# A change to a kernel

A Trainium2 kernel in raw Bass for eight cores. Each change is traced through the code before it is run; then its result is given, and at the end why.

## The inputs

From the reference program:

~~~python
kernel_name = 'mk_conv_seq_d1_conv_nchw512_aa349c'
_drawn_inputs = setup_inputs
def setup_inputs(seed: int = 0):
    np.random.seed(seed)
    _w = jnp.asarray
    def _rec_inputs():
        import jax
        import jax.numpy as jnp
        _gk = jax.random.key(seed)
        x = -0.000125 + 0.9999 * jax.random.normal(jax.random.fold_in(_gk, 1), (4, 512, 128, 128), jnp.float32)
        return x
    x = _rec_inputs()
    def _L0_conv_setup():
        import jax, jax.numpy as jnp
        import numpy as np
        DIM = 512
        NB = 8
        BS = DIM // NB
        MODES = (64, 33)
        LAM = 0.01
        B, H, W = (4, 128, 128)
        def _complex_linear(zr, zi, wr, wi, br, bi):
            yr = jnp.einsum('bhwni,nij->bhwnj', zr, wr) - jnp.einsum('bhwni,nij->bhwnj', zi, wi) + br
            yi = jnp.einsum('bhwni,nij->bhwnj', zr, wi) + jnp.einsum('bhwni,nij->bhwnj', zi, wr) + bi
            return (yr, yi)
        def _softshrink(y, lam):
            return jnp.sign(y) * jnp.maximum(jnp.abs(y) - lam, 0.0)
        key = jax.random.key(seed)
        ks = jax.random.split(key, 10)
        f32 = jnp.float32
        return {'x': jax.random.normal(ks[0], (B, DIM, H, W), dtype=f32), 'w1_real': jax.random.normal(ks[1], (NB, BS, BS), dtype=f32) * 0.02, 'w1_imag': jax.random.normal(ks[2], (NB, BS, BS), dtype=f32) * 0.02, 'b1_real': jax.random.normal(ks[3], (NB, BS), dtype=f32) * 0.02, 'b1_imag': jax.random.normal(ks[4], (NB, BS), dtype=f32) * 0.02, 'w2_real': jax.random.normal(ks[5], (NB, BS, BS), dtype=f32) * 0.02, 'w2_imag': jax.random.normal(ks[6], (NB, BS, BS), dtype=f32) * 0.02, 'b2_real': jax.random.normal(ks[7], (NB, BS), dtype=f32) * 0.02, 'b2_imag': jax.random.normal(ks[8], (NB, BS), dtype=f32) * 0.02, 'fuse_w': jax.random.normal(ks[9], (DIM, DIM), dtype=f32) * 0.02}
    _L0_conv_all = _L0_conv_setup()
    _L0_conv_in = {k: v for k, v in _L0_conv_all.items() if k in ('w1_real', 'w1_imag', 'b1_real', 'b1_imag', 'w2_real', 'w2_imag', 'b2_real', 'b2_imag', 'fuse_w', )}
    del _L0_conv_all
    return {
        "x": x,
        "L0_conv_w1_real": _L0_conv_in["w1_real"],
        "L0_conv_w1_imag": _L0_conv_in["w1_imag"],
        "L0_conv_b1_real": _L0_conv_in["b1_real"],
        "L0_conv_b1_imag": _L0_conv_in["b1_imag"],
        "L0_conv_w2_real": _L0_conv_in["w2_real"],
        "L0_conv_w2_imag": _L0_conv_in["w2_imag"],
        "L0_conv_b2_real": _L0_conv_in["b2_real"],
        "L0_conv_b2_imag": _L0_conv_in["b2_imag"],
        "L0_conv_fuse_w": _L0_conv_in["fuse_w"],
    }
def setup_inputs(seed=0):
    import zlib
    import numpy as np
    out = dict(_drawn_inputs(seed))
    spreads = {}
    factors = {'L0_conv_w1_real': 8.0,
     'L0_conv_w1_imag': 8.0,
     'L0_conv_b1_real': 8.0,
     'L0_conv_b1_imag': 8.0,
     'L0_conv_w2_real': 8.0,
     'L0_conv_w2_imag': 8.0,
     'L0_conv_b2_real': 8.0,
     'L0_conv_b2_imag': 8.0}
    for name, (base, spread) in spreads.items():
        noise = np.random.default_rng([zlib.crc32(name.encode()), seed]).standard_normal(out[name].shape)
        drawn = base * np.exp(spread * noise) if base else spread * noise
        out[name] = jnp.asarray(drawn.astype(out[name].dtype))
    for name, factor in factors.items():
        out[name] = (out[name] * factor).astype(out[name].dtype)
    return out
~~~

## The kernel

This version passes the check below.

~~~python
from contextlib import ExitStack
import concourse.bass as bass
from concourse import mybir
B, C, H, W = 4, 512, 128, 128
NB, BS = 8, 64
KH, KW = 64, 33
LAM = 0.01
P = 128
CORES = 8
CB = C // P
HO = H * B // CORES
R2 = 2 * KW
SN = R2
NCONST = R2 + 5 * P
FIRST = CB - 1
XC = 16
XB = 4
X_CHUNKS = P // XC
S1_C = 8
S1_JOBS = P // S1_C
S2_JOBS = (KW + 7) // 8
LN = 352
L_JOBS = KH * KW // LN
T_JOBS = 5
KN = KW - 1
I1_KW = 4
I1_JOBS = KN // (2 * I1_KW)
EB = 4
MLP_ORDER = (("s2", 0), ("s2", 1), ("l1", 0), ("s2", 2), ("l1", 1), ("l2", 0), ("s2", 3),
             ("l1", 2), ("s2", 4), ("l2", 1), ("l1", 3), ("l2", 2), ("l1", 4), ("l2", 3), ("l1", 5),
             ("t", 0), ("t", 1), ("l2", 4), ("l2", 5))
I2_BEFORE = (("l1", 2), ("l2", 2), ("l2", 3))
ETB = 3
TH = 4
TP = TH * W
TILES = HO // TH
AHEAD = [(0, k) for k in range(FIRST)] + [(1, 0), (1, 1), (0, CB - 1), (1, 2)]
PIECES = AHEAD + [(m, k) for m in range(TILES) for k in range(CB) if (m, k) not in AHEAD]
TURN = {piece: n for n, piece in enumerate(PIECES)}
def forward_jobs():
    last = CB - 1
    jobs = [("s1", j, 0) for j in range(S1_JOBS)]
    def last_rows_back(cb):
        return [("i1", 3, cb), ("i0", 0, cb)]
    for cb in range(CB):
        next_s1 = iter([("s1", j, cb + 1) for j in range(S1_JOBS)] if cb < last else [])
        def some_s1(n=1):
            return [job for _, job in zip(range(n), next_s1)]
        for stage, j in MLP_ORDER:
            if cb == last and (stage, j) in I2_BEFORE:
                jobs.append(("i2", I2_BEFORE.index((stage, j)), cb))
            if (stage, j) == ("s2", 0) or stage in ("l1", "l2"):
                jobs += some_s1()
            jobs.append((stage, j, cb))
            if cb == last and (stage, j) == ("s2", 0):
                jobs += last_rows_back(cb - 1)
        if cb < last:
            jobs += [("i1", 0, cb)] + some_s1() + [("i1", 1, cb), ("t", 2, cb), ("t", 3, cb), ("t", 4, cb)]
            jobs += some_s1(S1_JOBS) + [("i1", 2, cb)] + (last_rows_back(cb) if cb < last - 1 else [])
        else:
            jobs += [("i1", 0, cb), ("i1", 1, cb), ("t", 2, cb), ("t", 3, cb), ("t", 4, cb), ("i1", 2, cb)] + last_rows_back(cb)
            jobs += [("mix", 0, cb)] + [("i2", j, cb) for j in range(FIRST, len(AHEAD))] + [("mix", 1, cb)]
    return jobs
def slots():
    free, slot_of, before, user = [0, 1, 2, 3], [], [], {}
    for n, (stage, _, _) in enumerate(JOBS):
        slot = free.pop(0)
        if stage != "mix":
            free.append(slot)
        slot_of.append(slot)
        before.append(user.get(slot))
        user[slot] = n
    return slot_of, before, free
JOBS = forward_jobs()
SLOT, BEFORE, I2_SLOTS = slots()
DONE = {job: n + 1 for n, job in enumerate(JOBS)}
def spectral_mix(nc, xw, xp, mlp, bias, fuse_t, const, out, spill):
    fp32 = mybir.dt.float32
    fp32r = mybir.dt.float32r
    ALU = mybir.AluOpType
    ACT = mybir.ActivationFunctionType
    spill_store = spill.rearrange("k h (r m) c -> k (h r) m c", r=2)
    spill_load = spill.rearrange("k h m c -> k m h c")
    with ExitStack() as ctx:
        def sb(name, shape, dt=fp32):
            return ctx.enter_context(nc.sbuf_tensor(name, shape, dt))
        def sem(name):
            return ctx.enter_context(nc.semaphore(name))
        cst = sb("cst", [P, NCONST])
        f_w = cst[:, 0:SN]
        f_hr, f_hi, g_h, g_w, ident = [cst[:, R2 + P * n:R2 + P * (n + 1)] for n in range(5)]
        g_parts = sb("g_parts", [P, 2, W], fp32r)
        fuse_raw = sb("fuse_raw", [P, CB, C])
        fuse_hi = sb("fuse_hi", [P, CB, C], fp32r)
        fuse_lo = sb("fuse_lo", [P, CB, C], fp32r)
        mlp_w = sb("mlp_w", [P, 2, 4, P])
        mlp_b = sb("mlp_b", [P, 4])
        shrink_b = sb("shrink_b", [P, 2, 2])
        zero = sb("zero", [P, 4, BS])
        xbuf = sb("xbuf", [P, XB, XC * H])
        xc = xbuf[:, :, :].rearrange("p n (c h) -> p n c h", h=H)
        xt = xbuf[:, :, :].rearrange("p n (k q) -> p n k q", k=CB)
        modes = sb("modes", [P, 2, KW * KH])
        modes_k = modes[:, :, :].rearrange("p g (m k) -> p g m k", k=KH)
        shrunk = sb("shrunk", [P, 2, 2, 2, LN])
        with nc.sbuf_tensor("V", [P, KW, P], fp32) as V:
            pass
        sb("V_first", [P, KW * P - 4 * LN])
        hid = sb("hid", [P, 2, 2, LN])
        E_hi = sb("E_hi", [P, EB, 2 * I1_KW, P], fp32r)
        E_lo = sb("E_lo", [P, EB, 2 * I1_KW, P], fp32r)
        e0 = sb("e0", [P, CB, HO])
        with nc.sbuf_tensor("Bw", [P, 2, R2, P], fp32) as Bw:
            pass
        et, u_hi, u_lo = [], [], []
        for m in range(2):
            et.append(sb(f"et{m}", [P, TH, C], fp32r))
        u_hi.append(sb("u_hi0", [P, CB, TP], fp32r))
        u_lo.append(sb("u_lo0", [P, CB, TP], fp32r))
        sb("Bw_rest0", [P, P * R2 - 2 * (TH * C + CB * TP)])
        et.append(sb("et2", [P, TH, C], fp32r))
        u_hi.append(sb("u_hi1", [P, CB, TP], fp32r))
        u_lo.append(sb("u_lo1", [P, CB, TP], fp32r))
        ot_even = sb("ot_even", [P, CB, TP])
        sb("Bw_rest1", [P, P * R2 - TH * C - 3 * CB * TP])
        modes_flat = modes[:, :, :].rearrange("p g n -> p (g n)")
        u_odd, ot_odd = [modes_flat[:, n * CB * TP:(n + 1) * CB * TP].rearrange("p (k q) -> p k q", q=TP) for n in range(2)]
        u = [fuse_raw[:, :, :], u_odd]
        ot = [ot_even[:, :, :], ot_odd]
        ps = ctx.enter_context(nc.psum_tensor("ps", [P, 8, 512], fp32))
        def bank(n, half):
            return ps[:, 2 * SLOT[n] + half, :]
        def s1_out(n, half):
            return bank(n, half)[:, 0:4 * SN].rearrange("p (c m) -> p m c", m=SN)[:, 0:R2, :]
        def slot(n, p0):
            return ps[p0:p0 + 64, 2 * SLOT[n]:2 * SLOT[n] + 2, :].rearrange("p a n -> p (a n)")
        def i2_out(m, k):
            turn = TURN[m, k]
            slot = SLOT[JOBS.index(("i2", turn, CB - 1))] if turn < len(AHEAD) else I2_SLOTS[(turn - len(AHEAD)) % 2]
            return ps[:, 2 * slot:2 * slot + 2, :].rearrange("p a n -> p (a n)").rearrange("p (h g w) -> p h g w", g=2, w=W)
        def mix_out(o):
            return bank(JOBS.index(("mix", o // 2, CB - 1)), o % 2)
        f_w_in, const_in, g_hi_ready, g_ready = sem("f_w_in"), sem("const_in"), sem("g_hi_ready"), sem("g_ready")
        fuse_in, fuse_hi_ready, fuse_lo_ready = sem("fuse_in"), sem("fuse_hi_ready"), sem("fuse_lo_ready")
        zeroed, w_in, b_in, wneg_ready = sem("zeroed"), sem("w_in"), sem("b_in"), sem("wneg_ready")
        negb_ready, shrink_b_ready = sem("negb_ready"), sem("shrink_b_ready")
        x_first_in = sem("x_first_in")
        x_in = [sem(f"x_in{n}") for n in range(XB)]
        job_done = sem("job_done")
        PER = {"b_act": S1_JOBS, "b_dve": S1_JOBS, "z_act": S2_JOBS, "z_dve": S2_JOBS, "h_act": L_JOBS, "y_act": L_JOBS,
               "v_act": T_JOBS - 1, "v_dve": T_JOBS, "e0_act": 1, "e_act": I1_JOBS, "e_dve": I1_JOBS, "u_ready": 0}
        evac = {n: sem(n) for n in PER}
        pos_ready, d_ready = sem("pos_ready"), sem("d_ready")
        SPILLS = 2 * 16
        spilled = [sem(f"spilled{n}") for n in range(EB)]
        head_spilled = sem("head_spilled")
        et_in = [sem(f"et_in{n}") for n in range(ETB)]
        et_early_in = [sem(f"et_early_in{n}") for n in range(ETB)]
        et_third_in = [sem(f"et_third_in{n}") for n in range(2)]
        i2_done, mix_done = sem("i2_done"), sem("mix_done")
        ux_ready, u_ready, uhi_ready, ulo_ready = sem("ux_ready"), evac["u_ready"], sem("uhi_ready"), sem("ulo_ready")
        out_ready = sem("out_ready")
        stored = [sem(f"stored{n}") for n in range(2)]
        block = ctx.enter_context(nc.Block())
        def spilled_modes(eng, s):
            eng.wait_ge(spilled[s % EB], (s // EB + 1) * SPILLS)
        def spilled_blocks(eng, blocks):
            for s in range(blocks * I1_JOBS - EB, blocks * I1_JOBS):
                spilled_modes(eng, s)
        def et_loads(m):
            return 1 + m // ETB * CB
        def tile_in(eng, m):
            eng.wait_ge(x_in[m % XB], (CB * X_CHUNKS // XB + m // XB + 1) * 16)
        @block.sync
        def _(sp):
            sp.dma_start(cst[:, 0:SN], const[:, 0:SN]).then_inc(f_w_in, 16)
            for half in range(2):
                part = slice(half * S1_C * H, (half + 1) * S1_C * H)
                sp.dma_start(xbuf[:, 0, part], xw[0, :, part]).then_inc(x_in[0] if half else x_first_in, 16)
            def spill_modes(cb, j, rows, done):
                s = cb * I1_JOBS + j
                for part, (E, ready) in enumerate(((E_hi, "e_act"), (E_lo, "e_dve"))):
                    sp.wait_ge(evac[ready], s + 1)
                    m, p0, p1 = part * KN + 2 * I1_KW * j, 2 * rows.start, 2 * rows.stop
                    sp.dma_start(spill_store[cb, p0:p1, m:m + 2 * I1_KW, :].rearrange("p m c -> p (m c)"),
                                 E[p0:p1, s % EB, :, :].bitcast(fp32).rearrange("p m c -> p (m c)")).then_inc(done, 16)
            def load_modes(m, k, done):
                sp.dma_start(et[m % ETB][:, :, k * P:(k + 1) * P].bitcast(fp32), spill_load[k, :, m * TH:(m + 1) * TH, :]).then_inc(done, 16)
            def load_chunk(q):
                sp.dma_start(xbuf[:, q % XB, :], xw[q, :, :]).then_inc(x_in[q % XB], 16)
            def load_tile(m):
                sp.dma_start(xbuf[:, m % XB, :], xp[m, :, :]).then_inc(x_in[m % XB], 16)
            load_chunk(1)
            sp.dma_start(cst[:, SN:NCONST], const[:, SN:NCONST]).then_inc(const_in, 16)
            for q in range(2, XB):
                load_chunk(q)
            for stage, j, cb in JOBS:
                if stage == "s1" and (j + 1) * S1_C % XC == 0:
                    q = cb * X_CHUNKS + (j + 1) * S1_C // XC - 1 + XB
                    sp.wait_ge(job_done, DONE[stage, j, cb])
                    if q < CB * X_CHUNKS:
                        load_chunk(q)
                    else:
                        load_tile(q - CB * X_CHUNKS)
                    if q == 2 * X_CHUNKS:
                        sp.dma_start(fuse_raw[:, :, :], fuse_t.rearrange("(k c) o -> c k o", c=P)).then_inc(fuse_in, 16)
                elif stage == "i1" and cb < FIRST:
                    spill_modes(cb, j, range(HO), spilled[j % EB])
                elif (stage, j, cb) == ("s2", S2_JOBS - 1, CB - 2):
                    sp.wait_ge(job_done, DONE[stage, j, cb])
                    spilled_blocks(sp, FIRST - 1)
                    for m in range(2):
                        for k in range(FIRST - 1):
                            load_modes(m, k, et_early_in[m])
                elif (stage, j, cb) == ("s2", 1, CB - 1):
                    spilled_blocks(sp, FIRST)
                    for m in range(2):
                        load_modes(m, FIRST - 1, et_third_in[m])
                elif (stage, j, cb) == ("s2", S2_JOBS - 1, CB - 1):
                    sp.wait_ge(job_done, DONE[stage, j, cb])
                    for k in range(FIRST):
                        load_modes(2, k, et_early_in[2])
            head, tail = range(2 * TH), range(2 * TH, HO)
            for j in range(I1_JOBS - 2):
                spill_modes(CB - 1, j, range(HO), spilled[j % EB])
            for j in range(I1_JOBS - 2, I1_JOBS):
                spill_modes(CB - 1, j, head, head_spilled)
            for j in range(I1_JOBS - 2):
                spilled_modes(sp, FIRST * I1_JOBS + j)
            sp.wait_ge(head_spilled, 2 * SPILLS)
            for m in range(2):
                load_modes(m, FIRST, et_in[m])
            for j in range(I1_JOBS - 2, I1_JOBS):
                spill_modes(CB - 1, j, tail, spilled[j % EB])
            spilled_blocks(sp, CB)
            load_modes(2, FIRST, et_in[2])
            def store(m, k0, k1):
                sp.wait_ge(out_ready, m * CB + k1)
                sp.dma_start(out[m, :, k0 * TP:k1 * TP], ot[m % 2][:, k0:k1, :].rearrange("p k q -> p (k q)")).then_inc(stored[m % 2], 16)
            for m in range(ETB, TILES):
                if m == ETB:
                    sp.wait_ge(job_done, DONE["i2", TURN[0, CB - 1], CB - 1])
                elif m > ETB:
                    sp.wait_ge(i2_done, TURN[m - ETB, CB - 1] + 1 - len(AHEAD))
                for k in range(CB):
                    load_modes(m, k, et_in[m % ETB])
                if m >= XB:
                    store(m - XB, 0, CB)
                    load_tile(m)
            for m in range(TILES - XB, TILES - 1):
                store(m, 0, CB)
            for k in range(CB):
                store(TILES - 1, k, k + 1)
            for n in range(2):
                sp.wait_ge(stored[n], (TILES // 2 + (n == (TILES - 1) % 2) * (CB - 1)) * 16)
        @block.tensor
        def _(pe):
            mm = nc.tensor.matmul
            def taken(stage, j, cb):
                n = j + 1
                counts = {"s1": {"b_act": n, "b_dve": n}, "s2": {"z_act": n, "z_dve": n}, "l1": {"h_act": n}, "l2": {"y_act": n},
                          "t": {"v_act": min(n, T_JOBS - 1), "v_dve": n}, "i0": {"e0_act": n}, "i1": {"e_dve": n}, "i2": {"u_ready": n}, "mix": {}}[stage]
                return {name: cb * PER[name] + v for name, v in counts.items()}
            def inverse_w(m, k):
                turn = TURN[m, k]
                if turn == 0:
                    pe.wait_ge(g_ready, 1)
                if m < 2 and k < FIRST - 1:
                    pe.wait_ge(et_early_in[m], (FIRST - 1) * 16)
                elif m < 2 and k < FIRST:
                    pe.wait_ge(et_third_in[m], 16)
                elif m < ETB and k < FIRST:
                    pe.wait_ge(et_early_in[m], FIRST * 16)
                else:
                    pe.wait_ge(et_in[m % ETB], et_loads(m) * 16)
                if turn >= len(AHEAD) + 2:
                    pe.wait_ge(u_ready, turn - 1)
                for h in range(TH):
                    last = mm(i2_out(m, k)[:, h, :, :], et[m % ETB][:, h, k * P:(k + 1) * P], g_parts[:, :, :], start=True, stop=True)
                return last
            def mix(m, o, k):
                w_hi, w_lo = fuse_hi[:, k, o * P:(o + 1) * P], fuse_lo[:, k, o * P:(o + 1) * P]
                mm(mix_out(o), w_hi, u_hi[m % 2][:, k, :], start=(k == 0), stop=False)
                mm(mix_out(o), w_hi, u_lo[m % 2][:, k, :], start=False, stop=False)
                return mm(mix_out(o), w_lo, u_hi[m % 2][:, k, :], start=False, stop=(k == CB - 1))
            def parts_ready(m, k):
                pe.wait_ge(uhi_ready, TURN[m, k] + 1)
                pe.wait_ge(ulo_ready, TURN[m, k] + 1)
            def forward_job(n, stage, j, cb):
                def wait_for(inputs):
                    before = taken(*JOBS[BEFORE[n]]) if BEFORE[n] is not None else {}
                    for name in {**before, **inputs}:
                        pe.wait_ge(evac[name], max(before.get(name, 0), inputs.get(name, 0)))
                if stage == "s1":
                    wait_for({})
                    q, c0 = cb * X_CHUNKS + j * S1_C // XC, j * S1_C % XC
                    if q == 0 and c0 == 0:
                        pe.wait_ge(x_first_in, 16)
                    elif q == 0 or c0 == 0:
                        pe.wait_ge(x_in[q % XB], (q // XB + 1) * 16)
                    for i in range(S1_C):
                        for h0 in (0, H // 2):
                            last = mm(bank(n, i // 4)[h0:h0 + H // 2, (i % 4) * SN:(i % 4 + 1) * SN],
                                      xc[:, q % XB, c0 + i, h0:h0 + H // 2], f_w, start=True, stop=True)
                elif stage == "s2":
                    wait_for(taken("s1", S1_JOBS - 1, cb))
                    if j == 0 and cb == 0:
                        pe.wait_ge(const_in, 16)
                    for i in range(min(8, KW - 8 * j)):
                        kw = 8 * j + i
                        o = bank(n, i // 4)[:, (i % 4) * P:(i % 4 + 1) * P]
                        real_only = kw == KN
                        last = mm(o, Bw[:, cb % 2, kw, :], f_hr, start=True, stop=real_only)
                        if not real_only:
                            last = mm(o, Bw[:, cb % 2, KW + kw, :], f_hi, start=False, stop=True)
                elif stage in ("l1", "l2"):
                    if stage == "l1":
                        layer, src = 0, modes[:, :, j * LN:(j + 1) * LN]
                        wait_for(taken("s2", ((j + 1) * LN - 1) // KH // 8, cb))
                    else:
                        layer, src = 2, hid[:, j % 2, :, :]
                        wait_for(taken("l1", j, cb))
                    if j == 0:
                        pe.wait_ge(wneg_ready, cb + 1)
                    for i in range(2):
                        last = mm(bank(n, i)[:, 0:LN], mlp_w[:, cb % 2, layer + i, :], src[:, i, :], start=True, stop=True)
                elif stage == "t":
                    wait_for({})
                    if j % 2 == 0:
                        pe.wait_ge(d_ready, cb * L_JOBS - (-min(16 * (j // 2 + 1), KW) * KH // LN))
                    cols = [(j % 2, 16 * (j // 2) + 2 * i) for i in range(8)] if j < T_JOBS - 1 else [(0, KW - 2), (1, KW - 2)]
                    for i, (g, kw) in enumerate(cols):
                        last = nc.tensor.transpose(bank(n, i // 4)[:, (i % 4) * P:(i % 4 + 1) * P],
                                                   modes[:, g, kw * KH:(kw + 2) * KH], ident)
                elif stage == "i0":
                    wait_for(taken("t", T_JOBS - 1, cb))
                    last = mm(bank(n, 0)[:, 0:P], V[:, KN, :], g_h, start=True, stop=True)
                elif stage == "i2":
                    wait_for({})
                    last = inverse_w(*PIECES[j])
                elif stage == "mix":
                    wait_for({})
                    if j == 0:
                        pe.wait_ge(fuse_hi_ready, 1)
                        pe.wait_ge(fuse_lo_ready, 1)
                    for k in range(FIRST):
                        parts_ready(0, k)
                    for o in (2 * j, 2 * j + 1):
                        for k in range(FIRST):
                            last = mix(0, o, k)
                else:
                    kw0 = 2 * I1_KW * j
                    wait_for(taken("t", 2 * (kw0 // 16) + 1, cb))
                    for i in range(2):
                        last = mm(bank(n, i), g_h, V[:, kw0 + i * I1_KW:kw0 + (i + 1) * I1_KW, :], start=True, stop=True)
                last.then_inc(job_done, 1)
            pe.wait_ge(f_w_in, 16)
            for n, job in enumerate(JOBS):
                forward_job(n, *job)
            for slot in I2_SLOTS:
                n = max(n for n in range(len(JOBS)) if SLOT[n] == slot)
                for name, v in taken(*JOBS[n]).items():
                    pe.wait_ge(evac[name], v)
            for m in range(TILES):
                for o in range(CB):
                    if m + 1 < TILES and (m + 1, o) not in AHEAD:
                        inverse_w(m + 1, o).then_inc(i2_done, 1)
                    if m == 0:
                        if o == 0:
                            parts_ready(0, CB - 1)
                        mix(0, o, CB - 1).then_inc(mix_done, 1)
                        continue
                    pe.wait_ge(out_ready, (m - 1) * CB + o + 1)
                    for k in range(CB):
                        if o == 0:
                            parts_ready(m, k)
                        last = mix(m, o, k)
                    last.then_inc(mix_done, 1)
        @block.scalar
        def _(act):
            copy = nc.scalar.activation
            def raise_u(m, k):
                act.wait_ge(u_ready, TURN[m, k] + 1)
                if m >= 2:
                    act.wait_ge(mix_done, (m - 1) * CB)
                copy(u_hi[m % 2][:, k, :], u[m % 2][:, k, :], ACT.Copy).then_inc(uhi_ready, 1)
            def forward_job(n, stage, j, cb):
                if stage == "mix":
                    return
                if stage == "i2":
                    if j >= FIRST:
                        raise_u(*PIECES[j])
                    elif j:
                        raise_u(*PIECES[j - 1])
                    return
                act.wait_ge(job_done, DONE[stage, j, cb])
                if stage == "s1":
                    copy(Bw[:, cb % 2, :, S1_C * j:S1_C * j + 4], s1_out(n, 0), ACT.Copy).then_inc(evac["b_act"], 1)
                elif stage == "s2":
                    z = slot(n, 0).rearrange("p (m r h) -> p r m h", r=2, h=KH)
                    m = min(8, KW - 8 * j)
                    copy(modes_k[0:64, 0, 8 * j:8 * j + m, :], z[:, 0, 0:m, :], ACT.Copy)
                    copy(modes_k[64:128, 0, 8 * j:8 * j + m, :], z[:, 1, 0:m, :], ACT.Copy).then_inc(evac["z_act"], 1)
                elif stage == "l1":
                    if j == 0:
                        act.wait_ge(b_in, (cb + 1) * 16)
                    copy(hid[:, j % 2, 0, :], bank(n, 0)[:, 0:LN], ACT.Gelu, bias=mlp_b[:, 0:1])
                    copy(hid[:, j % 2, 1, :], bank(n, 1)[:, 0:LN], ACT.Gelu, bias=mlp_b[:, 1:2]).then_inc(evac["h_act"], 1)
                elif stage == "l2":
                    step = cb * L_JOBS + j
                    if step >= 2:
                        act.wait_ge(d_ready, step - 1)
                    if j == 0:
                        act.wait_ge(shrink_b_ready, cb + 1)
                    for sign in range(2):
                        for i in range(2):
                            last = copy(shrunk[:, j % 2, sign, i, :], bank(n, i)[:, 0:LN], ACT.Relu, scale=1.0 - 2 * sign,
                                        bias=shrink_b[:, sign, i:i + 1])
                    last.then_inc(evac["y_act"], 1)
                elif stage == "t":
                    if j < T_JOBS - 1:
                        m, c = 16 * (j // 2), BS * (j % 2)
                        d = slot(n, 0).rearrange("p (i r c) -> p i r c", r=2, c=BS)
                        copy(V[0:64, m:m + 16:2, c:c + BS], d[:, :, 0, :], ACT.Copy)
                        copy(V[64:128, m:m + 16:2, c:c + BS], d[:, :, 1, :], ACT.Copy).then_inc(evac["v_act"], 1)
                elif stage == "i0":
                    copy(e0[:, cb, :], bank(n, 0)[:, 0:P:2], ACT.Copy, scale=1.0 / W).then_inc(evac["e0_act"], 1)
                else:
                    s = cb * I1_JOBS + j
                    if s >= EB:
                        spilled_modes(act, s - EB)
                    both = ps[:, 2 * SLOT[n]:2 * SLOT[n] + 2, :].rearrange("p a (m c) -> p (a m) c", c=P)
                    copy(E_hi[:, s % EB, :, :], both, ACT.Copy).then_inc(evac["e_act"], 1)
                    if (j, cb) == (2, CB - 1):
                        raise_u(0, FIRST - 1)
            for n, job in enumerate(JOBS):
                if job == ("s1", S1_JOBS - 1, 0):
                    act.wait_ge(const_in, 16)
                    copy(g_parts[:, 0, :], g_w, ACT.Copy).then_inc(g_hi_ready, 1)
                if job == ("s2", 0, 2):
                    act.wait_ge(fuse_in, 16)
                    copy(fuse_hi[:, :, :], fuse_raw[:, :, :], ACT.Copy).then_inc(fuse_hi_ready, 1)
                forward_job(n, *job)
            for m, k in PIECES[len(AHEAD):]:
                raise_u(m, k)
        @block.vector
        def _(dve):
            copy = nc.vector.tensor_copy
            def form_u(m, k, ahead=False):
                s = TURN[m, k]
                if ahead:
                    dve.wait_ge(job_done, DONE["i2", s, CB - 1])
                else:
                    dve.wait_ge(i2_done, s + 1 - len(AHEAD))
                if s == 0:
                    dve.wait_ge(fuse_lo_ready, 1)
                if k == 0:
                    tile_in(dve, m)
                if (m, k) in ((0, 0), (0, FIRST)):
                    dve.wait_ge(evac["e0_act"], CB if k else FIRST)
                if m >= 2:
                    dve.wait_ge(uhi_ready, TURN[m - 2, k] + 1)
                    dve.wait_ge(ulo_ready, TURN[m - 2, k] + 1)
                rows = u[m % 2][:, k, :].rearrange("p (h w) -> p h w", w=W)
                x_in_tile = xt[:, m % XB, k, :].rearrange("p (h w) -> p h w", w=W)
                for h in range(TH):
                    last = nc.vector.scalar_tensor_tensor(rows[:, h, :], i2_out(m, k)[:, h, 0, :], e0[:, k, m * TH + h:m * TH + h + 1],
                                                          x_in_tile[:, h, :], ALU.add, ALU.add)
                last.then_inc(ux_ready, 1)
                dve.wait_ge(ux_ready, s + 1)
                nc.vector.tensor_tensor(rows, i2_out(m, k)[:, :, 1, :], rows, ALU.add).then_inc(u_ready, 1)
            def forward_job(n, stage, j, cb):
                if stage in ("i0", "mix", "l1"):
                    return
                if stage == "i2":
                    form_u(*PIECES[j], ahead=True)
                    return
                if stage == "l2":
                    step = cb * L_JOBS + j
                    dve.wait_ge(evac["y_act"], step + 1)
                    z = modes[:, :, j * LN:(j + 1) * LN]
                    nc.vector.tensor_tensor(z, shrunk[:, j % 2, 0, :, :], z, ALU.subtract).then_inc(pos_ready, 1)
                    dve.wait_ge(pos_ready, step + 1)
                    nc.vector.tensor_tensor(z, z, shrunk[:, j % 2, 1, :, :], ALU.subtract).then_inc(d_ready, 1)
                    return
                if stage == "i1":
                    s = cb * I1_JOBS + j
                    dve.wait_ge(evac["e_act"], s + 1)
                    if s >= EB:
                        spilled_modes(dve, s - EB)
                    both = ps[:, 2 * SLOT[n]:2 * SLOT[n] + 2, :].rearrange("p a (m c) -> p (a m) c", c=P)
                    nc.vector.tensor_tensor(E_lo[:, s % EB, :, :], both, E_hi[:, s % EB, :, :].bitcast(fp32),
                                            ALU.subtract).then_inc(evac["e_dve"], 1)
                    return
                dve.wait_ge(job_done, DONE[stage, j, cb])
                if stage == "s1":
                    copy(Bw[:, cb % 2, :, S1_C * j + 4:S1_C * j + 8], s1_out(n, 1)).then_inc(evac["b_dve"], 1)
                elif stage == "s2":
                    z = slot(n, 64).rearrange("p (m r h) -> p r m h", r=2, h=KH)
                    m = min(8, KW - 8 * j)
                    copy(modes_k[0:64, 1, 8 * j:8 * j + m, :], z[:, 0, 0:m, :])
                    copy(modes_k[64:128, 1, 8 * j:8 * j + m, :], z[:, 1, 0:m, :]).then_inc(evac["z_dve"], 1)
                else:
                    d = slot(n, 64).rearrange("p (i r c) -> p i r c", r=2, c=BS)
                    if j < T_JOBS - 1:
                        m, c = 16 * (j // 2), BS * (j % 2)
                        copy(V[0:64, m + 1:m + 16:2, c:c + BS], d[:, :, 0, :])
                        copy(V[64:128, m + 1:m + 16:2, c:c + BS], d[:, :, 1, :]).then_inc(evac["v_dve"], 1)
                    else:
                        v = V[:, KW - 1, :].rearrange("p (i c) -> p i c", c=BS)
                        copy(v[0:64], d[:, 0:2, 0, :])
                        copy(v[64:128], d[:, 0:2, 1, :]).then_inc(evac["v_dve"], 1)
            for n, job in enumerate(JOBS):
                if job == ("s2", 0, 0):
                    dve.wait_ge(g_hi_ready, 1)
                    nc.vector.tensor_tensor(g_parts[:, 1, :], g_w, g_parts[:, 0, :].bitcast(fp32), ALU.subtract).then_inc(g_ready, 1)
                if job == ("l1", 0, 2):
                    dve.wait_ge(fuse_hi_ready, 1)
                    nc.vector.tensor_tensor(fuse_lo[:, :, :], fuse_raw[:, :, :], fuse_hi[:, :, :].bitcast(fp32),
                                            ALU.subtract).then_inc(fuse_lo_ready, 1)
                forward_job(n, *job)
            def finish(m, o):
                if m >= 2 and o == 0:
                    dve.wait_ge(stored[m % 2], m // 2 * 16)
                dve.wait_ge(mix_done, m * CB + o + 1)
                nc.vector.tensor_tensor(ot[m % 2][:, o, :], mix_out(o), xt[:, m % XB, o, :], ALU.add).then_inc(out_ready, 1)
            for m in range(TILES):
                for k in range(CB):
                    if m + 1 < TILES and (m + 1, k) not in AHEAD:
                        form_u(m + 1, k)
                    if k:
                        finish(m, k - 1)
                finish(m, CB - 1)
        @block.gpsimd
        def _(pool):
            nc.gpsimd.memset(zero[:, :, :], 0.0).then_inc(zeroed, 1)
            pool.wait_ge(zeroed, 1)
            def load_mlp(cb):
                w = mlp_w[:, cb % 2, :, :]
                if cb >= 2:
                    pool.wait_ge(evac["y_act"], (cb - 1) * L_JOBS)
                pool.dma_start(w, mlp[cb, :, :, :]).then_inc(w_in, 16)
                pool.wait_ge(w_in, cb * 16 + 16)
                if cb:
                    pool.wait_ge(shrink_b_ready, cb)
                nc.gpsimd.tensor_tensor(w[64:128, :, 0:BS], zero[64:128, :, :], w[64:128, :, 0:BS],
                                        ALU.subtract).then_inc(wneg_ready, 1)
                if cb:
                    pool.wait_ge(evac["y_act"], cb * L_JOBS)
                pool.dma_start(mlp_b[:, :], bias[cb, :, :]).then_inc(b_in, 16)
                pool.wait_ge(b_in, cb * 16 + 16)
                pool.wait_ge(wneg_ready, cb + 1)
                nc.gpsimd.tensor_tensor(shrink_b[:, 1, :], zero[:, 0, 0:2], mlp_b[:, 2:4], ALU.subtract).then_inc(negb_ready, 1)
                nc.gpsimd.tensor_scalar(shrink_b[:, 0, :], mlp_b[:, 2:4], LAM, None, ALU.subtract)
                pool.wait_ge(negb_ready, cb + 1)
                nc.gpsimd.tensor_scalar(shrink_b[:, 1, :], shrink_b[:, 1, :], LAM, None, ALU.subtract).then_inc(shrink_b_ready, 1)
            for cb in range(CB):
                load_mlp(cb)
            for m, k in PIECES:
                pool.wait_ge(uhi_ready, TURN[m, k] + 1)
                if m >= 2:
                    pool.wait_ge(mix_done, (m - 1) * CB)
                nc.gpsimd.tensor_tensor(u_lo[m % 2][:, k, :], u[m % 2][:, k, :], u_hi[m % 2][:, k, :].bitcast(fp32),
                                        ALU.subtract).then_inc(ulo_ready, 1)
def transform_tables(shift):
    import numpy as np
    rows = (np.arange(H) + shift) % H
    t = 2 * np.pi * np.outer(rows, np.arange(KH)) / H
    f = 2 * np.pi * np.outer(np.arange(W), np.roll(np.arange(KW), -1)) / W
    back_h = t[0:HO].T
    back_w = f[:, :KN].T
    g_h = np.stack([np.concatenate([np.cos(back_h), -np.sin(back_h)], 0), np.concatenate([np.sin(back_h), np.cos(back_h)], 0)], 2)
    g_w = np.concatenate([np.cos(back_w), np.cos(back_w), -np.sin(back_w), -np.sin(back_w)], 0) * 2 / H
    parts = [np.concatenate([np.cos(f), -np.sin(f)], 1) / W,
             np.concatenate([np.cos(t), -np.sin(t)], 1), np.concatenate([np.sin(t), np.cos(t)], 1),
             g_h.reshape(P, P), g_w, np.eye(P)]
    return np.concatenate(parts, 1).astype(np.float32)
def kernel(x, L0_conv_w1_real, L0_conv_w1_imag, L0_conv_b1_real, L0_conv_b1_imag,
           L0_conv_w2_real, L0_conv_w2_imag, L0_conv_b2_real, L0_conv_b2_imag, L0_conv_fuse_w):
    import numpy as np
    import concourse.bacc as bacc
    from concourse.bass_utils import run_bass_kernel_spmd
    def stacked(wr, wi):
        wr, wi = np.asarray(wr), np.asarray(wi)
        return np.concatenate([np.concatenate([wr, wi], 2), np.concatenate([wi, wr], 2)], 1)
    layers = [stacked(L0_conv_w1_real, L0_conv_w1_imag), stacked(L0_conv_w2_real, L0_conv_w2_imag)]
    mlp = np.stack([w.reshape(CB, 2, P, P) for w in layers], 1).transpose(0, 3, 1, 2, 4).reshape(CB, P, 4, P)
    biases = [np.concatenate([np.asarray(r), np.asarray(i)], 1) for r, i in
              ((L0_conv_b1_real, L0_conv_b1_imag), (L0_conv_b2_real, L0_conv_b2_imag))]
    bias = np.stack([v.reshape(CB, 2, P) for v in biases], 1).transpose(0, 3, 1, 2).reshape(CB, P, 4)
    shared = {"mlp": np.ascontiguousarray(mlp), "bias": np.ascontiguousarray(bias),
              "fuse_t": np.ascontiguousarray(np.asarray(L0_conv_fuse_w).T)}
    x = np.asarray(x)
    in_maps = []
    for core in range(CORES):
        image, shift = core // 2, core % 2 * HO
        rolled = np.concatenate([x[image][:, shift:], x[image][:, :shift]], 1)
        xw = rolled.reshape(CB * X_CHUNKS, XC, H, W).transpose(0, 3, 1, 2).reshape(CB * X_CHUNKS, W, XC * H)
        xp = rolled[:, 0:HO].reshape(CB, P, TILES, TP).transpose(2, 1, 0, 3).reshape(TILES, P, CB * TP)
        in_maps.append({"xw": np.ascontiguousarray(xw), "xp": np.ascontiguousarray(xp), **shared, "const": transform_tables(shift)})
    nc = bacc.Bacc("TRN2", target_bir_lowering=False, num_devices=CORES)
    aps = [nc.dram_tensor(n, a.shape, mybir.dt.float32, kind="ExternalInput").ap() for n, a in in_maps[0].items()]
    out = nc.dram_tensor("out", (TILES, P, CB * TP), mybir.dt.float32, kind="ExternalOutput").ap()
    spill = nc.dram_tensor("spill", (CB, HO, 4 * KN, P), mybir.dt.float32, kind="Internal").ap()
    spectral_mix(nc, *aps, out, spill)
    r = run_bass_kernel_spmd(nc, in_maps, core_ids=list(range(CORES)))
    halves = [r.results[core]["out"].reshape(TILES, P, CB, TP).transpose(2, 1, 0, 3).reshape(C, HO, W) for core in range(CORES)]
    return np.stack([np.concatenate(halves[2 * b:2 * b + 2], 1) for b in range(B)])
~~~

## The check

Each version is built for the chip and then run in the instruction-level simulator with its race detector on. The run must end, and the outputs must be finite and agree with the reference within bounds. A version can fail by a data race, a semaphore race, a deadlock, NaN or inf, wrong values, a read of memory that it has not written, or a refusal by the build. The simulator fills memory that was never written with NaN and refuses most reads of bytes that still belong to an earlier tile.

## Change 1, to the kernel above

~~~diff
--- before.py
+++ after.py
@@ -18,7 +18,8 @@
 X_CHUNKS = P // XC
 S1_C = 8
 S1_JOBS = P // S1_C
-S2_JOBS = (KW + 7) // 8
+S2_JOBS = 6
+L_PAIRS = 3
 LN = 352
 L_JOBS = KH * KW // LN
 T_JOBS = 5
@@ -27,26 +28,47 @@
 I1_JOBS = KN // (2 * I1_KW)
 EB = 4
 MLP_ORDER = (("s2", 0), ("s2", 1), ("l1", 0), ("s2", 2), ("l1", 1), ("l2", 0), ("s2", 3),
-             ("l1", 2), ("s2", 4), ("l2", 1), ("l1", 3), ("l2", 2), ("l1", 4), ("l2", 3), ("l1", 5),
-             ("t", 0), ("t", 1), ("l2", 4), ("l2", 5))
+             ("l1", 2), ("s2", 4), ("l2", 1), ("l1", 3), ("s2", 5), ("l2", 2), ("l1", 4), ("l2", 3), ("t", 0), ("l1", 5),
+             ("l2", 4), ("t", 1), ("l2", 5))
+FIRST_ORDER = (("s1", 8), ("s2", 0), ("s1", 2), ("s2", 1), ("s1", 1), ("s2", 2), ("l1", 0), ("s1", 1), ("l1", 1), ("l2", 0),
+               ("s1", 1), ("l1", 2), ("l2", 1), ("s1", 1), ("l2", 2), ("s1", 2),
+               ("s2", 3), ("s2", 4), ("next", 1), ("l1", 3), ("next", 1), ("s2", 5), ("l1", 4), ("next", 2), ("l2", 3),
+               ("next", 2), ("l1", 5), ("next", 1), ("l2", 4), ("t", 0), ("next", 2), ("l2", 5), ("next", 1), ("t", 1), ("next", 2))
 I2_BEFORE = (("l1", 2), ("l2", 2), ("l2", 3))
 ETB = 3
 TH = 4
 TP = TH * W
 TILES = HO // TH
+def s2_part(cb, j):
+    return (j // 3, j % 3) if cb == 0 else (j % 2, j // 2)
+def mlp_part(cb, j):
+    return (j // L_PAIRS, j % L_PAIRS) if cb == 0 else (j % 2, j // 2)
+def s2_job(cb, g, a):
+    return 3 * g + a if cb == 0 else 2 * a + g
+def mlp_job(cb, g, p):
+    return L_PAIRS * g + p if cb == 0 else 2 * p + g
 AHEAD = [(0, k) for k in range(FIRST)] + [(1, 0), (1, 1), (0, CB - 1), (1, 2)]
 PIECES = AHEAD + [(m, k) for m in range(TILES) for k in range(CB) if (m, k) not in AHEAD]
 TURN = {piece: n for n, piece in enumerate(PIECES)}
 def forward_jobs():
     last = CB - 1
-    jobs = [("s1", j, 0) for j in range(S1_JOBS)]
+    jobs = []
+    first_s1 = iter([("s1", j, 0) for j in range(S1_JOBS)])
     def last_rows_back(cb):
         return [("i1", 3, cb), ("i0", 0, cb)]
     for cb in range(CB):
         next_s1 = iter([("s1", j, cb + 1) for j in range(S1_JOBS)] if cb < last else [])
         def some_s1(n=1):
             return [job for _, job in zip(range(n), next_s1)]
-        for stage, j in MLP_ORDER:
+        for stage, j in FIRST_ORDER if cb == 0 else MLP_ORDER:
+            if cb == 0:
+                if stage == "s1":
+                    jobs += [job for _, job in zip(range(j), first_s1)]
+                elif stage == "next":
+                    jobs += some_s1(j)
+                else:
+                    jobs.append((stage, j, cb))
+                continue
             if cb == last and (stage, j) in I2_BEFORE:
                 jobs.append(("i2", I2_BEFORE.index((stage, j)), cb))
             if (stage, j) == ("s2", 0) or stage in ("l1", "l2"):
@@ -110,7 +132,7 @@
         E_hi = sb("E_hi", [P, EB, 2 * I1_KW, P], fp32r)
         E_lo = sb("E_lo", [P, EB, 2 * I1_KW, P], fp32r)
         e0 = sb("e0", [P, CB, HO])
-        with nc.sbuf_tensor("Bw", [P, 2, R2, P], fp32) as Bw:
+        with nc.sbuf_tensor("Bw", [P, 2, 2, R2, BS], fp32) as Bw:
             pass
         et, u_hi, u_lo = [], [], []
         for m in range(2):
@@ -132,6 +154,8 @@
             return ps[:, 2 * SLOT[n] + half, :]
         def s1_out(n, half):
             return bank(n, half)[:, 0:4 * SN].rearrange("p (c m) -> p m c", m=SN)[:, 0:R2, :]
+        def chunks(n):
+            return ps[:, 2 * SLOT[n]:2 * SLOT[n] + 2, 0:LN]
         def slot(n, p0):
             return ps[p0:p0 + 64, 2 * SLOT[n]:2 * SLOT[n] + 2, :].rearrange("p a n -> p (a n)")
         def i2_out(m, k):
@@ -303,31 +327,36 @@
                             last = mm(bank(n, i // 4)[h0:h0 + H // 2, (i % 4) * SN:(i % 4 + 1) * SN],
                                       xc[:, q % XB, c0 + i, h0:h0 + H // 2], f_w, start=True, stop=True)
                 elif stage == "s2":
-                    wait_for(taken("s1", S1_JOBS - 1, cb))
+                    g, a = s2_part(cb, j)
+                    wait_for(taken("s1", (g + 1) * BS // S1_C - 1, cb))
                     if j == 0 and cb == 0:
                         pe.wait_ge(const_in, 16)
-                    for i in range(min(8, KW - 8 * j)):
-                        kw = 8 * j + i
-                        o = bank(n, i // 4)[:, (i % 4) * P:(i % 4 + 1) * P]
-                        real_only = kw == KN
-                        last = mm(o, Bw[:, cb % 2, kw, :], f_hr, start=True, stop=real_only)
-                        if not real_only:
-                            last = mm(o, Bw[:, cb % 2, KW + kw, :], f_hi, start=False, stop=True)
+                    def pair(m):
+                        return Bw[:, cb % 2, g, m:m + 2, :].rearrange("p m c -> p (m c)")
+                    if a < 2:
+                        for i in range(8):
+                            kw, o = 16 * a + 2 * i, bank(n, i // 4)[:, (i % 4) * P:(i % 4 + 1) * P]
+                            mm(o, pair(kw), f_hr, start=True, stop=False)
+                            last = mm(o, pair(KW + kw), f_hi, start=False, stop=True)
+                    else:
+                        for r in range(2):
+                            last = mm(bank(n, r)[0:BS, 0:KH], Bw[:, cb % 2, g, KN, :], f_hr[:, r * KH:(r + 1) * KH], start=True, stop=True)
                 elif stage in ("l1", "l2"):
+                    g, p = mlp_part(cb, j)
                     if stage == "l1":
-                        layer, src = 0, modes[:, :, j * LN:(j + 1) * LN]
-                        wait_for(taken("s2", ((j + 1) * LN - 1) // KH // 8, cb))
+                        layer, src = 0, modes[:, g, 2 * p * LN:2 * (p + 1) * LN].rearrange("p (i n) -> p i n", n=LN)
+                        wait_for(taken("s2", s2_job(cb, g, p), cb))
                     else:
                         layer, src = 2, hid[:, j % 2, :, :]
                         wait_for(taken("l1", j, cb))
                     if j == 0:
                         pe.wait_ge(wneg_ready, cb + 1)
                     for i in range(2):
-                        last = mm(bank(n, i)[:, 0:LN], mlp_w[:, cb % 2, layer + i, :], src[:, i, :], start=True, stop=True)
+                        last = mm(bank(n, i)[:, 0:LN], mlp_w[:, cb % 2, layer + g, :], src[:, i, :], start=True, stop=True)
                 elif stage == "t":
                     wait_for({})
-                    if j % 2 == 0:
-                        pe.wait_ge(d_ready, cb * L_JOBS - (-min(16 * (j // 2 + 1), KW) * KH // LN))
+                    g, p = (j % 2, j // 2 + 1) if j < T_JOBS - 1 else (1, L_PAIRS - 1)
+                    pe.wait_ge(d_ready, cb * L_JOBS + mlp_job(cb, g, p) + 1)
                     cols = [(j % 2, 16 * (j // 2) + 2 * i) for i in range(8)] if j < T_JOBS - 1 else [(0, KW - 2), (1, KW - 2)]
                     for i, (g, kw) in enumerate(cols):
                         last = nc.tensor.transpose(bank(n, i // 4)[:, (i % 4) * P:(i % 4 + 1) * P],
@@ -395,27 +424,29 @@
                     return
                 act.wait_ge(job_done, DONE[stage, j, cb])
                 if stage == "s1":
-                    copy(Bw[:, cb % 2, :, S1_C * j:S1_C * j + 4], s1_out(n, 0), ACT.Copy).then_inc(evac["b_act"], 1)
+                    copy(Bw[:, cb % 2, S1_C * j // BS, :, S1_C * j % BS:S1_C * j % BS + 4], s1_out(n, 0), ACT.Copy).then_inc(evac["b_act"], 1)
                 elif stage == "s2":
+                    g, a = s2_part(cb, j)
                     z = slot(n, 0).rearrange("p (m r h) -> p r m h", r=2, h=KH)
-                    m = min(8, KW - 8 * j)
-                    copy(modes_k[0:64, 0, 8 * j:8 * j + m, :], z[:, 0, 0:m, :], ACT.Copy)
-                    copy(modes_k[64:128, 0, 8 * j:8 * j + m, :], z[:, 1, 0:m, :], ACT.Copy).then_inc(evac["z_act"], 1)
+                    if a < 2:
+                        copy(modes_k[0:64, g, 16 * a:16 * a + 16:2, :], z[:, 0, :, :], ACT.Copy)
+                        copy(modes_k[64:128, g, 16 * a:16 * a + 16:2, :], z[:, 1, :, :], ACT.Copy).then_inc(evac["z_act"], 1)
+                    else:
+                        copy(modes_k[0:64, g, KN, :], bank(n, 0)[0:64, 0:KH], ACT.Copy).then_inc(evac["z_act"], 1)
                 elif stage == "l1":
                     if j == 0:
                         act.wait_ge(b_in, (cb + 1) * 16)
-                    copy(hid[:, j % 2, 0, :], bank(n, 0)[:, 0:LN], ACT.Gelu, bias=mlp_b[:, 0:1])
-                    copy(hid[:, j % 2, 1, :], bank(n, 1)[:, 0:LN], ACT.Gelu, bias=mlp_b[:, 1:2]).then_inc(evac["h_act"], 1)
+                    g, _ = mlp_part(cb, j)
+                    copy(hid[:, j % 2, :, :], chunks(n), ACT.Gelu, bias=mlp_b[:, g:g + 1]).then_inc(evac["h_act"], 1)
                 elif stage == "l2":
                     step = cb * L_JOBS + j
                     if step >= 2:
                         act.wait_ge(d_ready, step - 1)
                     if j == 0:
                         act.wait_ge(shrink_b_ready, cb + 1)
+                    g, _ = mlp_part(cb, j)
                     for sign in range(2):
-                        for i in range(2):
-                            last = copy(shrunk[:, j % 2, sign, i, :], bank(n, i)[:, 0:LN], ACT.Relu, scale=1.0 - 2 * sign,
-                                        bias=shrink_b[:, sign, i:i + 1])
+                        last = copy(shrunk[:, j % 2, sign, :, :], chunks(n), ACT.Relu, scale=1.0 - 2 * sign, bias=shrink_b[:, sign, g:g + 1])
                     last.then_inc(evac["y_act"], 1)
                 elif stage == "t":
                     if j < T_JOBS - 1:
@@ -434,7 +465,7 @@
                     if (j, cb) == (2, CB - 1):
                         raise_u(0, FIRST - 1)
             for n, job in enumerate(JOBS):
-                if job == ("s1", S1_JOBS - 1, 0):
+                if job == ("t", 0, 0):
                     act.wait_ge(const_in, 16)
                     copy(g_parts[:, 0, :], g_w, ACT.Copy).then_inc(g_hi_ready, 1)
                 if job == ("s2", 0, 2):
@@ -478,7 +509,8 @@
                 if stage == "l2":
                     step = cb * L_JOBS + j
                     dve.wait_ge(evac["y_act"], step + 1)
-                    z = modes[:, :, j * LN:(j + 1) * LN]
+                    g, p = mlp_part(cb, j)
+                    z = modes[:, g, 2 * p * LN:2 * (p + 1) * LN].rearrange("p (i n) -> p i n", n=LN)
                     nc.vector.tensor_tensor(z, shrunk[:, j % 2, 0, :, :], z, ALU.subtract).then_inc(pos_ready, 1)
                     dve.wait_ge(pos_ready, step + 1)
                     nc.vector.tensor_tensor(z, z, shrunk[:, j % 2, 1, :, :], ALU.subtract).then_inc(d_ready, 1)
@@ -494,12 +526,15 @@
                     return
                 dve.wait_ge(job_done, DONE[stage, j, cb])
                 if stage == "s1":
-                    copy(Bw[:, cb % 2, :, S1_C * j + 4:S1_C * j + 8], s1_out(n, 1)).then_inc(evac["b_dve"], 1)
+                    copy(Bw[:, cb % 2, S1_C * j // BS, :, S1_C * j % BS + 4:S1_C * j % BS + 8], s1_out(n, 1)).then_inc(evac["b_dve"], 1)
                 elif stage == "s2":
-                    z = slot(n, 64).rearrange("p (m r h) -> p r m h", r=2, h=KH)
-                    m = min(8, KW - 8 * j)
-                    copy(modes_k[0:64, 1, 8 * j:8 * j + m, :], z[:, 0, 0:m, :])
-                    copy(modes_k[64:128, 1, 8 * j:8 * j + m, :], z[:, 1, 0:m, :]).then_inc(evac["z_dve"], 1)
+                    g, a = s2_part(cb, j)
+                    if a < 2:
+                        z = slot(n, 64).rearrange("p (m r h) -> p r m h", r=2, h=KH)
+                        copy(modes_k[0:64, g, 16 * a + 1:16 * a + 16:2, :], z[:, 0, :, :])
+                        copy(modes_k[64:128, g, 16 * a + 1:16 * a + 16:2, :], z[:, 1, :, :]).then_inc(evac["z_dve"], 1)
+                    else:
+                        copy(modes_k[64:128, g, KN, :], bank(n, 1)[0:64, 0:KH]).then_inc(evac["z_dve"], 1)
                 else:
                     d = slot(n, 64).rearrange("p (i r c) -> p i r c", r=2, c=BS)
                     if j < T_JOBS - 1:
@@ -511,7 +546,7 @@
                         copy(v[0:64], d[:, 0:2, 0, :])
                         copy(v[64:128], d[:, 0:2, 1, :]).then_inc(evac["v_dve"], 1)
             for n, job in enumerate(JOBS):
-                if job == ("s2", 0, 0):
+                if job == ("t", 1, 0):
                     dve.wait_ge(g_hi_ready, 1)
                     nc.vector.tensor_tensor(g_parts[:, 1, :], g_w, g_parts[:, 0, :].bitcast(fp32), ALU.subtract).then_inc(g_ready, 1)
                 if job == ("l1", 0, 2):
~~~

### Trace

1. Hunks in order.
- Constants: `S2_JOBS` 5 to 6, `L_PAIRS = 3`, a new `MLP_ORDER`, a `FIRST_ORDER` for block 0, and the index helpers `s2_part`, `mlp_part`, `s2_job`, `mlp_job`.
- `forward_jobs`: block 0 interleaves its own s1 jobs with s2/l1/l2.
- `Bw` becomes `[P, 2, 2, R2, BS]`; `chunks(n)` is added, covering two banks and columns 0:352.
- PE: s2 multiplies pairs of kw for one channel group g. l1/l2 take one group and two chunks. t has new `d_ready` counts.
- ACT: s1, s2, l1 and l2 evacuations change, and the `g_parts[:, 0]` copy moves to ("t",0,0).
- DVE: s1, s2 and l2 change, and the `g_parts[:, 1]` subtract moves to ("t",1,0).

2. Job counts. The s1 entries are 8+2+1+1+1+1+2 = 16, all before ("s2",3). The next entries are 1+1+2+2+1+2+1+2 = 12, and `some_s1()` plus `some_s1(S1_JOBS)` give the last 4. s2, l1 and l2 each list 0..5 in ascending order. In `MLP_ORDER` s1 gets 1+12 jobs, then 1, then the remainder. Within each stage the order stays ascending in (cb, j), so the formula `cb * PER[name] + v` holds; `PER` uses 6 for z. The keys `I2_BEFORE`, ("s2",5,2), ("s2",1,3) and ("s2",5,3) all exist.

3. Is Bw the same size, and are its aliases still guarded? 2·2·66·64 = 16896 elements, equal to 2·66·128, and each half is 8448 as before. et0/et1/u0 lie in half 0, last read by ("s2",5,2); SP waits `DONE["s2", S2_JOBS - 1, CB - 2]`. et2 lies in half 1 and its early loads wait on ("s2",5,3). Closed.

4. Does the early s2 read unwritten Bw? For j=0, g=0 the wait is `taken("s1", 1*64//8 - 1)` = 8 on both b semaphores. s1 j writes group `8*j//64`, columns `8*j%64` to +8, so jobs 0..7 fill g=0. Jobs 8..15 write g=1, disjoint from what s2 0..2 read. s2 3 waits for 16, and all 16 s1 jobs precede it. In block 2, s1 rewrites half 0 after s2 of block 0 in PE order, and each evacuation waits on its own `job_done`. Closed.

5. s2 layout. `pair(m)` is 2·64 contiguous columns, giving output partitions 0–63 for even kw and 64–127 for odd kw; the free axis is (r h). The imaginary pairs start at 33+kw, at most 63, ending at 65, inside R2. ACT reads partitions 0–63 into kw 16a, 16a+2, ...; DVE reads 64–127 into 16a+1, ...; each has 8 rows of 64. r=0 goes to SBUF partitions 0–63 and r=1 to 64–127, as in the old meaning of `modes`. The two engines share banks but in different quadrants, which the Trainium skill's PSUM page permits. For a=2 both outputs sit on partitions 0–63: ACT reads bank 0 while DVE reads bank 1, so no bank is shared. kw 32 is the zero frequency, whose imaginary part was already omitted. For a < 2 each `start=True` is followed immediately by its accumulating partner, and for a=2 each matmul is `start=True, stop=True`, so clearing the bank's bits harms no open sum. Both z semaphores rise once per job.

6. l1 coverage. `modes[:, g, 704p:704(p+1)]` is kw 11p..11p+10. p=0 needs a=0; p=1 (11..21) needs a=0,1; p=2 (22..32) needs a=1,2. The wait is `s2_job(cb, g, p)`. Block 0: l1 4 is g=1,p=1, so s2 4, count 5. Block 1: l1 2 is g=0,p=1, so s2 2, count 9, including s2 0. Every named s2 precedes its l1: s2 5 before l1 4 in block 0, and s2 5 before l1 5 later. Weights `layer + g` are 0/1 and 2/3; biases `mlp_b[:, g]` and `shrink_b[:, sign, g]` match the former group index. `chunks(n)` reads only the 352 columns written in each bank, and only ACT reads them.

7. Can hid be overwritten early? `hid[j%2]` needs l2 j-2 before l1 j. In block 0: l2 0 precedes l1 2, l2 1 and 2 precede l1 3, l2 2 precedes l1 4, l2 3 precedes l1 5. In `MLP_ORDER`: l2 0/1/2/3 precede l1 2/3/4/5. ACT waits for l1's `job_done`, and the skill's TensorE page says matmuls complete in program order. `shrunk` waits `d_ready >= step-1`, the count of step-2's completion; six jobs per block keep the parity.

8. t is moved before the last l1/l2, while hid aliases the tail of V. V has 4224 elements and `V_first` has 2816, so hid occupies kw 22..32. t0/t1 write kw 0..15 only. t2, which reaches kw 31, is after l2 5. For the next block's l1 0, i1 3 and i0 of the previous block precede it in every block, including block 3 where they follow ("s2",0). Closed by the position of `last_rows_back`.

9. t's inputs. t0 reads g=0, kw 0..15, so p=0,1. Later blocks wait mlp_job = 2, count 6cb+3; block 0 waits job 1, count 2. t1 waits job 3 (count 4), or job 4 (count 5) in block 0. t2 waits job 4, or job 2 in block 0. t3 and t4 wait for all six, so t4's reads of both groups are covered. l2 3 precedes t0, and l2 3 or l2 5 precedes t1. Could DVE be writing what t0 reads? Its later in-place work is on g=1 or kw 22..32, which is disjoint.

10. In-place subtraction in l2 touches the same region as l1 j. l2 waited h_act, which follows l1, and l1 waited for the z evacuations up to that kw. Later s2 writes to that group start beyond it: p=0 ends at kw 10 and a=1 starts at 16; p=1 ends at 21 and a=2 writes 32. The next block's s2 evacuations follow t4 in PE order. `u_odd` in `modes` is first written at i2 3, after t4.

11. The moved `g_parts`. ACT waits const_in and then copies; DVE waits g_hi_ready at t1; PE waits g_ready at turn 0 in block 3. ACT at t0 depends on nothing from DVE's later work. Closed.

12. Cycles in block 3: DVE's i2 0 needs e0_act 3 from i0 of block 2, which lies after s2 0 and before i2 0. ACT at i2 1 waits u_ready 1, and DVE reached form_u at i2 0. ACT at i2 2 waits u_ready 2, raised at DVE's i2 1. SP issues `et_third_in` loads at s2 1, after the spill of i1 3. x tile 0 is loaded at s1 j=9 of block 3, run during block 2. SP's chunk loads for block 0 need only the matching s1 job. Slot waits refer to earlier jobs, and the maximum handles the same semaphore appearing twice. No cycle.

13. Weighing: no fault was met. The riskiest access is t0's early write to V beside live hid, closed by kw 0..15 lying inside `V_first`; next is the early s2 read of group 0, closed by its wait for 8 and the group-major Bw. The forecast is that the check passes.

Verdict before the run: it passes the check (chance of passing: 92 in 100).

### Result

The version passed the check.

## Why change 1 passed

A near version failed with a data race:

~~~text
PsumBankConflict: PSUM bank conflict (core 0): Activation READ(ps) and the earlier DVE READ(ps) both use PSUM bank 2, partitions 0-31, and nothing orders them: the earlier instruction is DVE instruction #16 and engine Activation is only synchronized with DVE instructions through #11.
Prior Instruction I-4382 : DVE TensorCopy wait:S[job_done]>=14 out=[dt.float32@modes_set+272384:[[4224, 64], [1, 64]]] in=[dt.float32@ps_set+1088:[[4096, 64], [1, 64]]]  update:S[z_dve]++1
[cut]
~~~

From that version to this one:

~~~diff
--- before.py
+++ after.py
@@ -340,5 +340,6 @@
                             last = mm(o, pair(KW + kw), f_hi, start=False, stop=True)
                     else:
-                        last = mm(bank(n, 0)[0:BS, 0:P], Bw[:, cb % 2, g, KN, :], f_hr, start=True, stop=True)
+                        for r in range(2):
+                            last = mm(bank(n, r)[0:BS, 0:KH], Bw[:, cb % 2, g, KN, :], f_hr[:, r * KH:(r + 1) * KH], start=True, stop=True)
                 elif stage in ("l1", "l2"):
                     g, p = mlp_part(cb, j)
@@ -432,5 +433,5 @@
                         copy(modes_k[64:128, g, 16 * a:16 * a + 16:2, :], z[:, 1, :, :], ACT.Copy).then_inc(evac["z_act"], 1)
                     else:
-                        copy(modes_k[0:64, g, KN, :], z[:, 0, 0, :], ACT.Copy).then_inc(evac["z_act"], 1)
+                        copy(modes_k[0:64, g, KN, :], bank(n, 0)[0:64, 0:KH], ACT.Copy).then_inc(evac["z_act"], 1)
                 elif stage == "l1":
                     if j == 0:
@@ -534,6 +535,5 @@
                         copy(modes_k[64:128, g, 16 * a + 1:16 * a + 16:2, :], z[:, 1, :, :]).then_inc(evac["z_dve"], 1)
                     else:
-                        z = slot(n, 0).rearrange("p (m r h) -> p r m h", r=2, h=KH)
-                        copy(modes_k[64:128, g, KN, :], z[:, 1, 0, :]).then_inc(evac["z_dve"], 1)
+                        copy(modes_k[64:128, g, KN, :], bank(n, 1)[0:64, 0:KH]).then_inc(evac["z_dve"], 1)
                 else:
                     d = slot(n, 64).rearrange("p (i r c) -> p i r c", r=2, c=BS)
~~~

The easiest place to break is s2 with `a == 2`, the kw = `KN` column. With only 64 channels the product falls on partitions 0–63, so the engines can no longer split the output by partition half as they do for `a < 2` (ACT 0–63, DVE `slot(n, 64)`).

This version splits by bank instead. PE writes `bank(n, r)[0:BS, 0:KH]` for r = 0 and 1. ACT reads `bank(n, 0)[0:64, 0:KH]` and DVE reads `bank(n, 1)[0:64, 0:KH]`.

The near version put both halves in `bank(n, 0)[0:BS, 0:P]`. Its message fits exactly. In `FIRST_ORDER`, ("s2", 2) is the 14th job, hence `job_done>=14`. It takes slot 1, whose first bank is 2. The DVE input starts at `ps_set+1088`, which is 2·512+64, the r = 1 half. The ACT read is the same job's: a later job in slot 1 would first wait for `z_dve`, and DVE instruction #11, the last one ACT is ordered after, is the copy of ("s1", 8), the slot's previous user. Both reads follow `job_done` and nothing orders one against the other.

The rule is in the Trainium skill's PSUM page and in the message: two engines may not touch one bank and quadrant unordered, even when both read, whatever the columns. Elsewhere s1 splits by bank, only ACT reads `chunks(n)`, and DVE's i1 read waits on `evac["e_act"]`.

The trace in hindsight. Step 5 decided it: "ACT reads bank 0 while DVE reads bank 1, so no bank is shared". That is exactly the line the near version lacked. Step 13 ranks t0's early write to V as the riskiest access instead, but that choice states no wrong fact. The recounts hold: 16 s1 and 12 "next" jobs, the Bw total of 16896, hid at kw 22..32, and t counts of 2 and 5 in block 0. The simulator pass settles the detector's view of the s2 banks, the early group-0 reads, the hid alias and the moved `g_parts`. A run on the chip is not run.

To carry over. When a change shrinks a matmul's output to fewer partitions, recheck how the two evacuating engines divide it: unless one read is ordered after the other, each must keep its own bank or its own 32-partition quadrants, since disjoint columns of one bank do not separate even two reads.
